# A change to a kernel

A Trainium2 kernel in raw Bass. Each change is traced through the code before it is run; then its result is given, and at the end why.

## The inputs

From the reference program:

~~~python
kernel_name = 'mk_early_fusion_embed_d1_tok_img512_r4_fb93b4'
~~~

The reference program's inputs, by name, type and shape:

~~~text
x: float32 [16, 1, 128, 128]
x_txt: int32 [16, 77]
mask_BS_f1_0: float32 [16, 77]
L0_tok_W1_w: float32 [128, 256]
L0_tok_W1_b: float32 [128]
L0_tok_W1_sw: float32 [128, 256]
L0_tok_W1_sb: float32 [128]
L0_tok_W2_w: float32 [128, 256]
L0_tok_W2_b: float32 [128]
L0_tok_W2_sw: float32 [128, 256]
L0_tok_W2_sb: float32 [128]
L0_tok_W3_w: float32 [128, 128]
L0_tok_W3_b: float32 [128]
L0_tok_eps_in1: float32 [256]
L0_tok_eps_out1: float32 [128]
L0_tok_eps_in2: float32 [256]
L0_tok_eps_out2: float32 [128]
L0_txt_item_emb: float32 [100001, 128]
L0_txt_pos_emb: float32 [200, 128]
L0_txt_Wq: float32 [4, 128, 128]
L0_txt_bq: float32 [4, 128]
L0_txt_Wk: float32 [4, 128, 128]
L0_txt_bk: float32 [4, 128]
L0_txt_Wv: float32 [4, 128, 128]
L0_txt_bv: float32 [4, 128]
L0_txt_Wo: float32 [4, 128, 128]
L0_txt_bo: float32 [4, 128]
L0_txt_ln1_g: float32 [4, 128]
L0_txt_ln1_b: float32 [4, 128]
L0_txt_ln2_g: float32 [4, 128]
L0_txt_ln2_b: float32 [4, 128]
L0_txt_W1: float32 [4, 128, 512]
L0_txt_b1: float32 [4, 512]
L0_txt_W2: float32 [4, 512, 128]
L0_txt_b2: float32 [4, 128]
L0_txt_lnf_g: float32 [128]
L0_txt_lnf_b: float32 [128]
L0_attn_w_qkv: float32 [384, 128]
L0_attn_b_qkv: float32 [384]
L0_attn_w_u: float32 [128, 128]
L0_attn_b_u: float32 [128]
L0_attn_w_out: float32 [128, 128]
L0_attn_b_out: float32 [128]
L0_ffn_gate_w: float32 [16, 128]
L0_ffn_expert_bias: float32 [16]
L0_ffn_shared_gate_up: float32 [256, 128]
L0_ffn_shared_down: float32 [128, 128]
L0_ffn_expert_gate_up: float32 [16, 256, 128]
L0_ffn_expert_down: float32 [16, 128, 128]
~~~

## The kernel

This version passes the check below. Parts that the changes do not touch are left out, as marked.

~~~python
from contextlib import ExitStack
import numpy as np
import concourse.bass as bass
from concourse import mybir
F32 = mybir.dt.float32
F32R = mybir.dt.float32r
BF16 = mybir.dt.bfloat16
I32 = mybir.dt.int32
U32 = mybir.dt.uint32
ALU = mybir.AluOpType
ACT = mybir.ActivationFunctionType
AX = mybir.AxisListType
P = 128
D = 128
B = 16
NH, HD = 8, 16
VW = HD + 1
LAYERS = 4
S_IMG, S_TXT = 64, 77
S_ALL = S_IMG + S_TXT
K_JOINT = S_ALL // 2 + 1
IMG_TILES = B * S_IMG // P
TXT_TOKENS = B * S_TXT
TXT_TILES = -(-TXT_TOKENS // P)
TILES = IMG_TILES + TXT_TILES
LAST_ROWS = TXT_TOKENS - (TXT_TILES - 1) * P
COLS = TILES * P
T0 = IMG_TILES * P
FF = 4
E = 16
CHUNK_TILES = 3
CHUNK = CHUNK_TILES * P
CHUNKS = TILES // CHUNK_TILES
EW = 3 * D
STAGE = 4
EPS = 1e-5
FAR = -1e30
Q_SCALE = 1.0 / np.sqrt(HD)
EXP_CAP = 30.0
IMG_GROUPS = [(0, 4), (4, 4)]
TXT_GROUPS = [(8, 4), (12, 3), (15, 3)]
ALL_GROUPS = IMG_GROUPS + TXT_GROUPS
NG = len(TXT_GROUPS)
NI = len(IMG_GROUPS)
NA = len(ALL_GROUPS)
OUT_GROUPS = [(0, 4), (8, 4), (4, 2), (12, 3), (6, 2), (15, 3)]
NO = len(OUT_GROUPS)
OUT_EARLY = 4
ROUTE_TILES = [t for t0, nt in OUT_GROUPS for t in range(t0, t0 + nt)]
ROUTE_PARTS = [(0, sum(nt for _, nt in OUT_GROUPS[:OUT_EARLY])), (sum(nt for _, nt in OUT_GROUPS[:OUT_EARLY]), TILES)]
LOGIT_BANKS, GATE_BANKS = (6, 4), (0, 1, 2, 3, 5, 7)
TXT_SPARE = {11: (8, 2, 2), 12: (10, 2, 2)}
ALL_SPARE = {22: (0, 2, 4), 23: (2, 2, 4), 24: (8, 2, 4), 25: (10, 2, 4), 30: (4, 2, 6), 31: (12, 2, 6), 32: (14, 1, 6)}
TOK_STEPS = {3: 0, 4: 1}
TOK_TILES = IMG_TILES // LAYERS
TXT_ADDS = len(TXT_SPARE) + 2
ADDS = TXT_ADDS + NG
SPARE_COL = NH * VW
QK_ORDER = [("T", 0), ("QK", 0), ("T", 1), ("V", 0), ("QK", 1), ("T", 2), ("V", 1), ("QK", 2), ("V", 2)]
FFN_ORDER = ([(0, 0), ("O", 2), (0, 1), ("T", 1), (0, 2), (0, 3), (1, 0), (1, 1), ("T", 2), (1, 2), (1, 3), ("W", 0),
              ("I", 0)]
             + [(2, f) for f in range(FF)] + [("W", 1), ("W", 2)])
JOINT_ORDER = [("T", 0), ("T", 1), ("QKU", 0), ("QKU", 1), ("T", 2), ("T", 3), ("QKU", 2), ("V", 0), ("T", 4), ("V", 1),
               ("QKU", 3), ("V", 2), ("QKU", 4), ("V", 3)]
Q_BANKS, K_BANKS, V_BANKS = (6, 4, 1), (7, 0, 2), (6, 4, 5, 7)
T1_BANKS, T2_BANKS = (2, 3, 5), (1, 0, 1)
OUT_BANKS = (0, 1, 2, 3, 5, 7)
HIDDEN_BANKS, W2_BANKS = (2, 3, 5, 6, 7), (4, 0, 1)
TOK_BANK = 5
C_ID, C_CAUSAL, C_JOINT, C_MASKL, C_HEAD, C_POS = 0, 128, 205, 276, 353, 361
C_IOTA = 489
C_ALL = 505
PAD_ROW = 96
V_G1, V_B1, V_BQ, V_BK, V_G2, V_B2, V_BF = 0, 1, 2, 3, 4, 5, 6
V_ALL = 10
R_BV, R_BO, R_B2 = 0, 128, 256
JV_BQ, JV_BK, JV_BU = 0, 1, 2
JR_BV, JR_BO, JR_W3B, JR_FG, JR_FB, JR_EB = 0, 128, 256, 384, 512, 640
JR_ALL = 656
class Unit:
    def __init__(self, nq, nk, qcol, kslot, vals, mask_l, mask_r, c_off, kexp_no):
        self.nq, self.nk, self.qcol, self.kslot, self.vals = nq, nk, qcol, kslot, vals
        self.mask_l, self.mask_r, self.c_off, self.kexp_no = mask_l, mask_r, c_off, kexp_no
def norm_no(l, k):
    return l * (2 * NG + 1) + k
class Passed:
    def __init__(self, l):
        self.l = l
    def __call__(self, k):
        return self.l * B + k
    def group(self, g):
        return self.l * (B // 4) + g
    def values(self):
        return self.l * 4 + 4
def build(nc, a, out):
    ctx = ExitStack()
    with ctx:
        def sb(name, shape, dt=F32):
            return ctx.enter_context(nc.sbuf_tensor(name, shape, dt))
        def sem(name):
            return ctx.enter_context(nc.semaphore(name))
        const = sb("const", [P, C_ALL])
        ident = const[:, C_ID:C_ID + P]
        ident_bf = sb("ident_bf", [P, P], BF16)
        mask_l_bf = sb("mask_l_bf", [P, S_TXT], BF16)
        txt_mask = sb("txt_mask", [P, B, S_TXT], BF16)
        joint_mask = sb("joint_mask", [P, K_JOINT], BF16)
        pad_col = sb("pad_col", [P, B])
        pad_col1 = sb("pad_col1", [P, B])
        head_mask = const[:, C_HEAD:C_HEAD + NH]
        eps_t = sb("eps_t", [P, TILES])
        half_t = sb("half_t", [P, TILES])
        x_tok = sb("x_tok", [P, TILES, D])
        x_norm = sb("x_norm", [P, TILES, D])
        hT = sb("hT", [P, COLS])
        qT = sb("qT", [P, COLS])
        kT = sb("kT", [P, COLS])
        uT = sb("uT", [P, COLS])
        ctxT = sb("ctxT", [P, COLS])
        stats = sb("stats", [P, TILES, 6])
        mv = sb("mv", [P, TILES, 2])
        wait_carrier = sb("wait_carrier", [1, 1])
        table_carrier = sb("table_carrier", [1, 1])
        veps = sb("veps", [P, TILES])
        rstd = sb("rstd", [P, TILES])
        k_exp = sb("k_exp", [P, 2, NH * S_TXT])
        v_joint = sb("v_joint", [P, B, NH, VW])
        probs = sb("probs", [P, 2, 2, 4 * S_TXT])
        probsT = sb("probsT", [P, 2, 2, 4 * S_TXT])
        pad_in = probsT[:].rearrange("p a b k -> p (a b k)")
        neg_max = sb("neg_max", [P, 2, NH])
        r_den = sb("r_den", [P, NH])
        ctx_sb_t = sb("ctx_sb_t", [P, 2, D])
        jw = sb("jw", [P, 5 * D])
        jvec = sb("jvec", [P, 3])
        jrow = sb("jrow", [P, JR_ALL])
        idx = sb("idx", [P, TXT_TILES], I32)
        w_gate = sb("w_gate", [P, E])
        select = sb("select", [P, E, P], F32R)
        gateT = sb("gateT", [P, COLS], F32R)
        top8 = sb("top8", [P, TILES, 8])
        place = sb("place", [P, TILES, 8], U32)
        gsum = sb("gsum", [P, TILES])
        oT_t = sb("oT_t", [P, CHUNK])
        slots = qT[:].rearrange("p (k s t) -> p k s t", k=3, s=2)
        silu_t, su_t, hg_t = slots[:, 0], slots[:, 1], slots[:, 2]
        def after_keys(k):
            n = TILES * E
            return kT[:, k * n:(k + 1) * n].rearrange("p (t e) -> p t e", t=TILES)
        aff, route, route2, route3 = (after_keys(k) for k in range(4))
        with ExitStack() as early:
            def sbe(name, shape, dt=F32):
                return early.enter_context(nc.sbuf_tensor(name, shape, dt))
            v_txt = sbe("v_txt", [P, B, NH, VW])
            gelu_t = sbe("gelu_t", [P, 2, FF, 512])
            w_qkv_t = sbe("w_qkv_t", [P, 3 * D])
            w_o_t = sbe("w_o_t", [P, D])
            w_1_t = sbe("w_1_t", [P, FF * D])
            w_2_t = sbe("w_2_t", [P, FF, D])
            vec = sbe("vec", [P, V_ALL])
            row = sbe("row", [P, 3 * D])
            patches = sbe("patches", [P, 2, T0])
            tok_w = sbe("tok_w", [P, 2, 2, D])
            tok_sw = sbe("tok_sw", [P, 2, 2, D])
            tok_w3 = sbe("tok_w3", [P, D])
            tok_b = sbe("tok_b", [P, 4])
            noise = sbe("noise", [P, 6 + 2 * D])
            noise_abs = sbe("noise_abs", [P, 6 + 2 * D])
            noise_root = sbe("noise_root", [P, 6 + 2 * D])
            noise_sign = sbe("noise_sign", [P, 6 + 2 * D])
            tok_bn = sbe("tok_bn", [P, 2])
            gate_t = sbe("gate_t", [P, TOK_TILES * P])
            inner_t = sbe("inner_t", [P, TOK_TILES * P])
            cap_t = sbe("cap_t", [P, TOK_TILES * P])
            exp_t = sbe("exp_t", [P, TOK_TILES * P])
            ratio_t = sbe("ratio_t", [P, TOK_TILES * P])
            mid_t = sbe("mid_t", [P, TOK_TILES * P])
            img_t = sbe("img_t", [P, TOK_TILES, D])
            img_stats = sbe("img_stats", [P, TOK_TILES, 6])
            img_mv = sbe("img_mv", [P, TOK_TILES, 2])
            img_veps = sbe("img_veps", [P, TOK_TILES])
            img_rstd = sbe("img_rstd", [P, TOK_TILES])
            pos_b = sbe("pos_b", [P, D])
        w_stage = sb("w_stage", [P, STAGE, EW])
        w_hi = sb("w_hi", [P, E + 1, EW], F32R)
        w_lo = sb("w_lo", [P, E + 1, EW], F32R)
        h_hi = sb("h_hi", [P, COLS], F32R)
        h_lo = sb("h_lo", [P, COLS], F32R)
        hg_hi = sb("hg_hi", [P, 2, CHUNK], F32R)
        hg_lo = sb("hg_lo", [P, 2, CHUNK], F32R)
        gates = sb("gates", [P, TILES, 2 * E], F32R)
        ps = ctx.enter_context(nc.psum_tensor("ps", [P, 8, 512], F32))
        s_const = sem("s_const")
        s_tokin = sem("s_tokin")
        s_idx = sem("s_idx")
        s_txtin = sem("s_txtin")
        s_pos = sem("s_pos")
        s_gather = [sem(f"s_gather{g}") for g in range(NG)]
        s_joint = sem("s_joint")
        s_gate = sem("s_gate")
        s_expert = [sem(f"s_expert{k}") for k in range(STAGE)]
        whi_sb = sem("whi_sb")
        wlo_sb = sem("wlo_sb")
        hhi_sb = sem("hhi_sb")
        hlo_sb = sem("hlo_sb")
        hghi_sb = sem("hghi_sb")
        hglo_sb = sem("hglo_sb")
        s_wqkv, s_wo, s_w1, s_w2 = sem("s_wqkv"), sem("s_wo"), sem("s_w1"), sem("s_w2")
        s_vec, s_row = sem("s_vec"), sem("s_row")
        s_zero = sem("s_zero")
        s_masks = sem("s_masks")
        s_dve = sem("s_dve")
        s_act = sem("s_act")
        noise_ready = sem("noise_ready")
        tokw_ready = sem("tokw_ready")
        tok_psum = sem("tok_psum")
        tok_taken = sem("tok_taken")
        tok_cap = sem("tok_cap")
        tok_exp = sem("tok_exp")
        tok_num = sem("tok_num")
        tok_den = sem("tok_den")
        tok_rec = sem("tok_rec")
        tok_part = sem("tok_part")
        tok_mid = sem("tok_mid")
        embedded = sem("embedded")
        x_upd = sem("x_upd")
        ln_stats = sem("ln_stats")
        ln_mv = sem("ln_mv")
        ln_eps = sem("ln_eps")
        ln_rstd = sem("ln_rstd")
        xn_ready = sem("xn_ready")
        xT_psum = sem("xT_psum")
        hT_sb = sem("hT_sb")
        q_psum, k_psum, v_psum, u_psum = sem("q_psum"), sem("k_psum"), sem("v_psum"), sem("u_psum")
        q_sb, k_sb, v_sb, u_sb = sem("q_sb"), sem("k_sb"), sem("v_sb"), sem("u_sb")
        kexp_sb = sem("kexp_sb")
        bias_added = sem("bias_added")
        scores_psum = sem("scores_psum")
        max_sb = sem("max_sb")
        shifted_sb = sem("shifted_sb")
        probs_sb = sem("probs_sb")
        pT_psum = sem("pT_psum")
        pT_sb = sem("pT_sb")
        o_psum = sem("o_psum")
        rden_sb = sem("rden_sb")
        ctx_sb = sem("ctx_sb")
        c_psum = sem("c_psum")
        ctxT_sb = sem("ctxT_sb")
        wo_psum = sem("wo_psum")
        w1_psum = sem("w1_psum")
        gelu_sb = sem("gelu_sb")
        w2_psum = sem("w2_psum")
        silu_ctx = sem("silu_ctx")
        gated_sb = sem("gated_sb")
        gained = sem("gained")
        txt_done = sem("txt_done")
        x_joint = sem("x_joint")
        lg_psum = sem("lg_psum")
        aff_sb = sem("aff_sb")
        gates_sb = sem("gates_sb")
        gT_psum = sem("gT_psum")
        gT_sb = sem("gT_sb")
        g_psum, up_psum, gb_psum = sem("g_psum"), sem("up_psum"), sem("gb_psum")
        silu_sb = sem("silu_sb")
        su_sb = sem("su_sb")
        hg_sb = sem("hg_sb")
        d_psum = sem("d_psum")
        oT_sb = sem("oT_sb")
        oT_psum = sem("oT_psum")
        final_sb = sem("final_sb")
        s_out = sem("s_out")
        def kview(slot, nk):
            return k_exp[:, slot, 0:NH * nk].rearrange("p (h k) -> p h k", h=NH)
        def text_units():
            return [Unit(S_TXT, S_TXT, T0 + b * S_TXT, kview(b % 2, S_TXT), v_txt[:, b],
                         mask_l_bf[0:PAD_ROW + 1, :], txt_mask[0:PAD_ROW + 1, b, :],
                         (b % 4) * S_TXT, b) for b in range(B)]
        def joint_units():
            units = []
            for b in range(B):
                keys = kview(b % 2, K_JOINT)
                units.append(Unit(S_IMG, S_IMG, b * S_IMG, keys, v_joint[:, b], ident_bf[0:S_IMG, :],
                                  txt_mask[0:S_IMG, 0, 0:S_IMG], (b % 2) * S_IMG, b))
                units.append(Unit(S_TXT, K_JOINT, T0 + b * S_TXT, keys, v_joint[:, b], ident_bf[0:S_TXT, :],
                                  joint_mask[0:S_TXT, :], 2 * S_IMG + (b % 2) * S_TXT, b))
            return units
        def scores_at(i, u):
            s = 2 * (i % 2)
            return ps[0:u.nq, s:s + 2, 0:4 * u.nk]
        def attend_pe(pe, units, at, kexp_at, spare, project, added, before=lambda i: None,
                      after=lambda i: None):
            n = len(units)
            for i in range(n + 3):
                if i < n:
                    u = units[i]
                    pe.wait_ge(kexp_sb, kexp_at(u.kexp_no + 1))
                    if i >= 2:
                        pe.wait_ge(shifted_sb, at(i - 1))
                    for half in range(2):
                        s = 2 * (i % 2) + half
                        dst = ps[0:u.nq, s, 0:4 * u.nk]
                        nc.tensor.matmul(dst, qT[:, u.qcol:u.qcol + u.nq],
                                         u.kslot[:, 4 * half:4 * half + 4, 0:u.nk],
                                         start=True, stop=False, skip_group_check=True)
                        last = nc.tensor.matmul(dst, u.mask_l[:, 0:u.nq],
                                                u.mask_r.unsqueeze(1).broadcast_to([u.mask_r.shape[0], 4, u.nk]),
                                                start=False, stop=True, skip_group_check=True)
                    last.then_inc(scores_psum, 1)
                before(i)
                if i == 1:
                    pe.wait_ge(v_sb, at.values() - 1)
                if i == 2:
                    pe.wait_ge(v_sb, at.values())
                if 0 <= i - 1 < n:
                    u, j = units[i - 1], i - 1
                    pe.wait_ge(probs_sb, at(j + 1))
                    if j >= 1:
                        pe.wait_ge(pT_sb, at(j))
                    for h in range(NH):
                        last = nc.tensor.transpose(
                            ps[0:u.nk, 4 + h // 4, (h % 4) * u.nq:(h % 4 + 1) * u.nq],
                            probs[0:u.nq, j % 2, h // 4, (h % 4) * u.nk:(h % 4 + 1) * u.nk],
                            ident[0:u.nq, 0:u.nq])
                    last.then_inc(pT_psum, 1)
                if 0 <= i - 2 < n:
                    u, j = units[i - 2], i - 2
                    if j >= 1:
                        pe.wait_ge(ctx_sb, at(j))
                    if i - 1 in spare:
                        added(i - 1)
                    if i in spare:
                        project(i)
                    pe.wait_ge(pT_sb, at(j + 1))
                    for h in range(NH):
                        last = nc.tensor.matmul(
                            ps[0:u.nq, 6, h * VW:(h + 1) * VW],
                            probsT[0:u.nk, j % 2, h // 4, (h % 4) * u.nq:(h % 4 + 1) * u.nq],
                            u.vals[0:u.nk, h, :], start=True, stop=True)
                    last.then_inc(o_psum, 1)
                after(i)
                if 0 <= i - 3 < n:
                    u, j = units[i - 3], i - 3
                    pe.wait_ge(ctx_sb, at(j + 1))
                    if j % 4 == 0 and j >= 4:
                        pe.wait_ge(ctxT_sb, at.group(j // 4))
                    nc.tensor.transpose(ps[:, 7, u.c_off:u.c_off + u.nq], ctx_sb_t[0:u.nq, j % 2, :],
                                        ident[0:u.nq, 0:u.nq]).then_inc(c_psum, 1)
        def attend_act(act, units, at, evict_ctx, beside=lambda i: None):
            n = len(units)
            for i in range(n + 3):
                if 0 <= i - 1 < n:
                    u, j = units[i - 1], i - 1
                    act.wait_ge(pT_psum, at(j + 1))
                    if j >= 2:
                        act.wait_ge(o_psum, at(j - 1))
                    nc.scalar.activation(probsT[0:u.nk, j % 2, :, 0:4 * u.nq], ps[0:u.nk, 4:6, 0:4 * u.nq],
                                         ACT.Copy).then_inc(pT_sb, 1)
                if i < n:
                    u = units[i]
                    act.wait_ge(shifted_sb, at(i + 1))
                    nc.scalar.activation(probs[0:u.nq, i % 2, :, 0:4 * u.nk], probs[0:u.nq, i % 2, :, 0:4 * u.nk],
                                         ACT.Exp).then_inc(probs_sb, 1)
                if 0 <= i - 3 < n and (i - 3) % 4 == 3:
                    act.wait_ge(c_psum, at(i - 2))
                    evict_ctx((i - 3) // 4)
                beside(i)
        def attend_dve(dve, units, at, beside):
            n = len(units)
            for i in range(n + 2):
                if i < n:
                    u = units[i]
                    dve.wait_ge(scores_psum, at(i + 1))
                    nc.vector.tensor_reduce(
                        neg_max[0:u.nq, i % 2, :].rearrange("p (a h) -> p a h", a=2),
                        scores_at(i, u).rearrange("p a (h k) -> p a h k", h=4),
                        AX.X, ALU.max, negate=True).then_inc(max_sb, 1)
                    dve.wait_ge(max_sb, at(i + 1))
                    if i >= 2:
                        dve.wait_ge(pT_psum, at(i - 1))
                    nc.vector.tensor_tensor(
                        probs[0:u.nq, i % 2, :, 0:4 * u.nk].rearrange("p a (h k) -> p a h k", h=4),
                        scores_at(i, u).rearrange("p a (h k) -> p a h k", h=4),
                        neg_max[0:u.nq, i % 2, :].rearrange("p (a h) -> p a h", a=2).unsqueeze(3)
                        .broadcast_to([u.nq, 2, 4, u.nk]), ALU.add).then_inc(shifted_sb, 1)
                if 0 <= i - 2 < n:
                    u, j = units[i - 2], i - 2
                    dve.wait_ge(o_psum, at(j + 1))
                    o = ps[0:u.nq, 6, 0:NH * VW].rearrange("p (h w) -> p h w", h=NH)
                    nc.vector.reciprocal(r_den[0:u.nq, :], o[:, :, HD]).then_inc(rden_sb, 1)
                    dve.wait_ge(rden_sb, at(j + 1))
                    if j >= 2:
                        dve.wait_ge(c_psum, at(j - 1))
                    nc.vector.tensor_tensor(
                        ctx_sb_t[0:u.nq, j % 2, :].rearrange("p (h w) -> p h w", h=NH), o[:, :, 0:HD],
                        r_den[0:u.nq, :].unsqueeze(2).broadcast_to([u.nq, NH, HD]),
                        ALU.mult).then_inc(ctx_sb, 1)
                beside(i)
        def spread_keys(slot, nk, parts):
            at, dst = 0, kview(slot, nk)
            for col, n in parts:
                last = nc.gpsimd.tensor_tensor(
                    dst[:, :, at:at + n], kT[:, col:col + n].unsqueeze(1).broadcast_to([P, NH, n]),
                    head_mask.unsqueeze(2).broadcast_to([P, NH, n]), ALU.mult)
                at += n
            last.then_inc(kexp_sb, 1)
        def tile_stats(t0, nt):
            for t in range(t0, t0 + nt):
                last = nc.vector.bn_stats(stats[:, t, :], x_tok[:, t, :])
            return last
        def norm_moments(dve, group, n):
            t0, nt = group
            dve.wait_ge(ln_stats, n)
            nc.vector.memset(wait_carrier[:], 0.0)
            for t in range(t0, t0 + nt):
                last = nc.vector.bn_aggr(mv[:, t, :], stats[:, t, :])
            last.then_inc(ln_mv, 1)
        def norm_apply(dve, group, n):
            t0, nt = group
            dve.wait_ge(ln_rstd, n)
            for t in range(t0, t0 + nt):
                last = nc.vector.tensor_scalar(x_norm[:, t, :], x_tok[:, t, :], mv[:, t, 0:1],
                                               rstd[:, t:t + 1], ALU.subtract, ALU.mult)
            last.then_inc(xn_ready, 1)
        def norm_root(pool, group, n):
            s = slice(group[0], group[0] + group[1])
            pool.wait_ge(ln_mv, n)
            nc.gpsimd.tensor_tensor(veps[:, s], mv[:, s, 1], eps_t[:, s], ALU.add).then_inc(ln_eps, 1)
            pool.wait_ge(ln_eps, n)
            nc.gpsimd.tensor_tensor(rstd[:, s], veps[:, s], half_t[:, s], ALU.pow).then_inc(ln_rstd, 1)
        def norm_transpose(pe, group, n, bank):
            t0, nt = group
            pe.wait_ge(xn_ready, n)
            for t in range(t0, t0 + nt):
                last = nc.tensor.transpose(ps[:, bank, (t - t0) * P:(t - t0 + 1) * P], x_norm[:, t, :], ident)
            last.then_inc(xT_psum, 1)
        def group_cols(group):
            return slice(group[0] * P, (group[0] + group[1]) * P)
        def bank_cols(bank, group, col=0):
            return ps[:, bank, col:col + group[1] * P].rearrange("p (t d) -> p t d", t=group[1])
        def project_tokens(weights, src, t0, nt, b, col=0):
            for t in range(t0, t0 + nt):
                last = nc.tensor.matmul(ps[:, b, col + (t - t0) * P:col + (t - t0 + 1) * P], src[:, t * P:(t + 1) * P],
                                        weights, start=True, stop=True)
            return last
        def row_of(r, n, rows=P):
            return r[0:rows].unsqueeze(1).broadcast_to([rows, n, r.shape[1]])
        block = ctx.enter_context(nc.Block())
        @block.sync
        def _(sp):
            sp.dma_start(idx[:, 0:TXT_TILES - 1],
                         a["tokens"]).then_inc(s_idx, 16)
            sp.dma_start(idx[0:LAST_ROWS, TXT_TILES - 1:TXT_TILES],
                         a["tokens_end"]).then_inc(s_idx, 16)
            sp.dma_start(const[:], a["const"]).then_inc(s_const, 16)
            sp.dma_start(pad_in[PAD_ROW:PAD_ROW + 1, :], a["pad_row"]).then_inc(s_txtin, 16)
            sp.dma_start(pad_col[0:S_TXT, :], a["pad_col"]).then_inc(s_txtin, 16)
            n9 = (TXT_TILES - 1) * P
            sp.dma_start(x_norm[:, IMG_TILES:TILES - 1, :],
                         a["pos"][0:n9, :].rearrange("(t p) d -> p t d", p=P)).then_inc(s_pos, 16)
            sp.dma_start(x_norm[0:LAST_ROWS, TILES - 1, :], a["pos"][n9:TXT_TOKENS, :]).then_inc(s_pos, 16)
            sp.dma_start(w_qkv_t[:], a["w_qkv"][0:P, :]).then_inc(s_wqkv, 16)
            sp.dma_start(vec[:], a["vec"][0:P, :]).then_inc(s_vec, 16)
            sp.dma_start(row[:], a["row"][0:1, :].broadcast_to([P, 3 * D])).then_inc(s_row, 16)
            sp.dma_start(patches[:].rearrange("p c t -> p (c t)"), a["patches"]).then_inc(s_tokin, 16)
            sp.dma_start(w_o_t[:], a["w_o"][0:P, :]).then_inc(s_wo, 16)
            sp.dma_start(w_1_t[:], a["w_1"][0:P, :]).then_inc(s_w1, 16)
            sp.dma_start(w_2_t[:].rearrange("p f d -> p (f d)"), a["w_2"][0:P, :]).then_inc(s_w2, 16)
            with sp.Fori(1, LAYERS) as l:
                lo = l * P
                sp.wait_ge(v_psum, l * 4)
                sp.dma_start(w_qkv_t[:], a["w_qkv"][bass.ds(lo, P), :]).then_inc(s_wqkv, 16)
                sp.wait_ge(wo_psum, l * TXT_ADDS)
                sp.dma_start(w_o_t[:], a["w_o"][bass.ds(lo, P), :]).then_inc(s_wo, 16)
                sp.wait_ge(w1_psum, l * (NG * FF))
                sp.dma_start(w_1_t[:], a["w_1"][bass.ds(lo, P), :]).then_inc(s_w1, 16)
                sp.wait_ge(gelu_sb, l * (NG * FF))
                sp.dma_start(vec[:], a["vec"][bass.ds(lo, P), :]).then_inc(s_vec, 16)
                sp.wait_ge(bias_added, l * (1 + NG))
                sp.dma_start(row[:], a["row"][bass.ds(l, 1), :].broadcast_to([P, 3 * D])).then_inc(s_row, 16)
                sp.wait_ge(w2_psum, l * NG)
                sp.dma_start(w_2_t[:].rearrange("p f d -> p (f d)"), a["w_2"][bass.ds(lo, P), :]
                             ).then_inc(s_w2, 16)
            sp.wait_ge(w2_psum, LAYERS * NG)
            sp.wait_ge(bias_added, LAYERS * (1 + NG))
            for e in range(E + 1):
                if e >= STAGE:
                    sp.wait_ge(wlo_sb, e - STAGE + 1)
                    sp.wait_ge(whi_sb, e - STAGE + 1)
                sp.dma_start(w_stage[:, e % STAGE, :], a["w_exp"][e * P:(e + 1) * P, :]
                             ).then_inc(s_expert[e % STAGE], 16)
            with sp.Fori(0, CHUNKS) as c:
                sp.wait_ge(final_sb, c + 2)
                sp.dma_start(out[bass.ds(c * CHUNK, CHUNK), :].rearrange("(t p) d -> p t d", p=P),
                             x_tok[:, bass.ds(c * CHUNK_TILES, CHUNK_TILES), :]).then_inc(s_out, 16)
            sp.wait_ge(s_out, 16 * CHUNKS)
        @block.gpsimd
        def _(pool):
            nc.gpsimd.memset(x_tok[:, TILES - 1, :], 0.0).then_inc(s_zero, 1)
            pool.wait_ge(s_idx, 32)
            pool.wait_ge(s_zero, 1)
            for t in range(TXT_TILES):
                rows = P if t < TXT_TILES - 1 else LAST_ROWS
                pool.indirect_dma_start(
# ... lines 504 to 511 left out
            nc.gpsimd.memset(ctxT[:, T0 + TXT_TOKENS:COLS], 0.0).then_inc(s_zero, 1)
            nc.gpsimd.memset(v_joint[:], 1.0).then_inc(s_zero, 1)
            nc.gpsimd.memset(gateT[:].bitcast(F32), 0.0).then_inc(s_zero, 1)
            pool.wait_ge(s_zero, 6)
# ... lines 516 to 561 left out
            for b in range(B):
                if b == 0:
                    pool.wait_ge(k_sb, LAYERS * NG + NA)
                if b >= 2:
                    pool.wait_ge(scores_psum, LAYERS * B + 2 * (b - 1))
                spread_keys(b % 2, K_JOINT, [(b * S_IMG, S_IMG), (T0 + b * S_TXT, K_JOINT - S_IMG)])
                if b == 3:
                    pool.wait_ge(xn_ready, base + NG)
# ... lines 570 to 601 left out
        def _(act):
# ... lines 603 to 617 left out
            def text_ctx(g):
                w = 4 * S_TXT
                nc.scalar.activation(ctxT[:, T0 + g * w:T0 + (g + 1) * w], ps[:, 7, 0:w],
                                     ACT.Copy).then_inc(ctxT_sb, 1)
            def joint_ctx(g):
                wi, wt = 2 * S_IMG, 2 * S_TXT
                nc.scalar.activation(ctxT[:, g * wi:(g + 1) * wi], ps[:, 7, 0:wi], ACT.Copy)
                nc.scalar.activation(ctxT[:, T0 + g * wt:T0 + (g + 1) * wt], ps[:, 7, wi:wi + wt],
                                     ACT.Copy).then_inc(ctxT_sb, 1)
            def norm_out(group, n, bank, gain=None, shift=None):
                act.wait_ge(xT_psum, n)
                dst, src = hT[:, group_cols(group)], ps[:, bank, 0:group[1] * P]
                if gain is None:
                    ins = nc.scalar.activation(dst, src, ACT.Copy)
                else:
                    ins = nc.scalar.activation(dst, src, ACT.Identity, bias=shift, scale=gain)
                ins.then_inc(hT_sb, 1)
            with act.Fori(0, LAYERS) as l:
# ... lines 636 to 645 left out
                def text_beside(i):
                    if i == 17:
                        norm_out(TXT_GROUPS[0], l * (2 * NG) + (NG + 1), T2_BANKS[0],
                                 vec[:, V_G2:V_G2 + 1], vec[:, V_B2:V_B2 + 1])
                    if i == 5:
                        act.wait_ge(tok_cap, l + 1)
                        nc.scalar.activation(exp_t[:], cap_t[:], ACT.Exp).then_inc(tok_exp, 1)
# ... lines 653 to 681 left out
            def silu_context(groups, ctx_groups):
                act.wait_ge(ctxT_sb, LAYERS * 4 + ctx_groups)
                for group in groups:
                    s = group_cols(group)
                    nc.scalar.activation(hT[:, s], ctxT[:, s], ACT.Silu).then_inc(silu_ctx, 1)
            def joint_beside(i):
                if i == 19:
                    silu_context(OUT_GROUPS[0:2], 4)
                if i == 27:
                    silu_context(OUT_GROUPS[2:4], 6)
                if i >= 2 and i % 2 == 0:
                    e = i // 2 - 1
                    act.wait_ge(s_expert[e % STAGE], 16 * (e // STAGE + 1))
                    nc.scalar.activation(w_hi[:, e, :], w_stage[:, e % STAGE, :], ACT.Copy).then_inc(whi_sb, 1)
# ... lines 696 to 699 left out
            def affinities(part):
                r0, r1 = ROUTE_PARTS[part]
                act.wait_ge(lg_psum, part + 1)
                nc.scalar.activation(kT[:, r0 * E:r1 * E], ps[:, LOGIT_BANKS[part], r0 * E:r1 * E],
                                     ACT.Sigmoid).then_inc(aff_sb, 1)
# ... lines 705 to 719 left out
            with act.Fori(0, CHUNKS // 2) as c:
                for p in range(n + 4):
# ... lines 722 to 733 left out
                    if p >= 3 and (p - 3) % (E + 1) == E:
# ... lines 735 to 738 left out
                        nc.scalar.activation(oT_t[:], ps[:, 6 + k, 0:CHUNK], ACT.Copy).then_inc(oT_sb, 1)
        @block.tensor
        def _(pe):
            pe.wait_ge(s_const, 16)
            pe.wait_ge(s_masks, 1)
            with pe.Fori(0, LAYERS) as l:
                pe.wait_ge(s_wqkv, l * 16 + 16)
                def values(j):
                    if j == 0:
                        pe.wait_ge(q_sb, l * NG + 1)
                    if j == 1:
                        pe.wait_ge(q_sb, l * NG + 2)
                        pe.wait_ge(hT_sb, l * (2 * NG) + 2)
                    for b in range(4 * j, 4 * j + 4):
                        col = T0 + b * S_TXT
                        last = nc.tensor.matmul(ps[0:S_TXT, V_BANKS[j], (b % 4) * D:(b % 4 + 1) * D],
                                                hT[:, col:col + S_TXT], w_qkv_t[:, 2 * D:3 * D],
                                                start=True, stop=True)
                    last.then_inc(v_psum, 1)
                for what, g in QK_ORDER:
# ... lines 759 to 766 left out
                    rhs = hT[:, t0 * P:(t0 + nt) * P]
                    nc.tensor.matmul(ps[:, Q_BANKS[g], 0:nt * P], w_qkv_t[:, 0:D], rhs,
                                     start=True, stop=True).then_inc(q_psum, 1)
                    nc.tensor.matmul(ps[:, K_BANKS[g], 0:nt * P], w_qkv_t[:, D:2 * D], rhs,
                                     start=True, stop=True).then_inc(k_psum, 1)
                pe.wait_ge(q_sb, l * NG + NG)
                pe.wait_ge(k_sb, l * NG + NG)
                def added(i):
                    if i in TOK_STEPS:
                        pe.wait_ge(tok_taken, l * 3 + (TOK_STEPS[i] + 1))
                    else:
                        pe.wait_ge(x_upd, l * ADDS + (1 + list(TXT_SPARE).index(i)))
                def project(i):
                    if i in TOK_STEPS:
# ... lines 781 to 785 left out
                        for m in range(2):
                            at = SPARE_COL + m * P
                            for h in range(2):
                                last = nc.tensor.matmul(ps[:, 6, at:at + P], tok_w[:, m, h, :],
                                                        patches[:, h, tok], start=(h == 0), stop=(h == 1))
                        last.then_inc(tok_psum, 1)
# ... lines 792 to 796 left out
                def project_second(i):
                    if i == 1:
                        values(3)
                    if i == 16:
                        pe.wait_ge(ctxT_sb, l * 4 + 3)
                        project_tokens(w_o_t[:], ctxT, TXT_GROUPS[1][0], TXT_GROUPS[1][1], 0).then_inc(wo_psum, 1)
                def transpose_first(i):
                    if i == 17:
                        norm_transpose(pe, TXT_GROUPS[0], norm_no(l, NG + 1), T2_BANKS[0])
# ... lines 806 to 808 left out
                for what, f in FFN_ORDER:
# ... lines 810 to 818 left out
                    elif what == "W":
# ... lines 820 to 823 left out
                        for t in range(nt):
                            for k in range(FF):
                                last = nc.tensor.matmul(ps[:, W2_BANKS[f], t * P:(t + 1) * P],
                                                        gelu_t[:, f % 2, k, t * P:(t + 1) * P], w_2_t[:, k, :],
                                                        start=(k == 0), stop=(k == FF - 1))
                        last.then_inc(w2_psum, 1)
                    else:
                        (t0, nt), j = TXT_GROUPS[what], what * FF + f
                        pe.wait_ge(hT_sb, l * (2 * NG) + (NG + what + 1))
                        if j >= 5:
                            pe.wait_ge(gelu_sb, l * (NG * FF) + (j - 4))
                        nc.tensor.matmul(ps[:, HIDDEN_BANKS[j % 5], 0:nt * P], w_1_t[:, f * D:(f + 1) * D],
                                         hT[:, t0 * P:(t0 + nt) * P], start=True, stop=True
                                         ).then_inc(w1_psum, 1)
# ... lines 838 to 841 left out
            def joint_values(j):
                pe.wait_ge(hT_sb, hbase + (3, 4, 4, 5)[j])
                for b in range(4 * j, 4 * j + 4):
                    s = slice((b % 4) * D, (b % 4 + 1) * D)
                    nc.tensor.matmul(ps[0:S_IMG, 1 + j, s], hT[:, b * S_IMG:(b + 1) * S_IMG],
                                     jw[:, 2 * D:3 * D], start=True, stop=True)
                    col = T0 + b * S_TXT
                    last = nc.tensor.matmul(ps[S_IMG:K_JOINT, 1 + j, s], hT[:, col:col + K_JOINT - S_IMG],
                                            jw[:, 2 * D:3 * D], start=True, stop=True)
                last.then_inc(v_psum, 1)
            for what, g in JOINT_ORDER:
# ... lines 853 to 861 left out
                for m, b, psum_sem, sb_sem in ((0, 5, q_psum, q_sb), (1, 6, k_psum, k_sb), (3, 7, u_psum, u_sb)):
                    if g >= 1:
                        before = 0 if m == 3 else LAYERS * NG
                        pe.wait_ge(sb_sem, before + g)
                    nc.tensor.matmul(ps[:, b, 0:nt * P], jw[:, m * D:(m + 1) * D], rhs,
                                     start=True, stop=True).then_inc(psum_sem, 1)
            pe.wait_ge(q_sb, LAYERS * NG + NA)
# ... lines 869 to 871 left out
            def added_joint(i):
                pe.wait_ge(x_joint, 1 + list(ALL_SPARE).index(i))
            def project_joint(i):
                t0, nt, ctx_groups = ALL_SPARE[i]
                pe.wait_ge(gated_sb, 2 if ctx_groups == 4 else 4)
                project_tokens(jw[:, 4 * D:5 * D], uT, t0, nt, 6, SPARE_COL).then_inc(wo_psum, 1)
            attend_pe(pe, joint_units(), Passed(LAYERS), lambda k: LAYERS * B + k, ALL_SPARE, project_joint,
                      added_joint)
            def logits(part):
                r0, r1 = ROUTE_PARTS[part]
                for r in range(r0, r1):
                    t = ROUTE_TILES[r]
                    last = nc.tensor.matmul(ps[:, LOGIT_BANKS[part], r * E:(r + 1) * E], hT[:, t * P:(t + 1) * P],
                                            w_gate[:], start=True, stop=True)
                last.then_inc(lg_psum, 1)
# ... lines 887 to 902 left out
            for g, (t0, nt) in enumerate(OUT_GROUPS):
                if g in (0, OUT_EARLY):
                    pe.wait_ge(gates_sb, 1 if g == 0 else 2)
                for k in range(nt):
                    r = ROUTE_TILES.index(t0 + k)
                    last = nc.tensor.transpose(ps[0:2 * E, GATE_BANKS[g], k * P:(k + 1) * P],
                                               gates[:, r, :].bitcast(F32), ident)
                last.then_inc(gT_psum, 1)
# ... lines 911 to 913 left out
            n = 2 * (E + 1)
            def split_product(dst, w, e, x_hi, x_lo, start=True, stop=True):
                nc.tensor.matmul(dst, w_lo[:, e, w * D:(w + 1) * D], x_hi, start=start, stop=False)
                nc.tensor.matmul(dst, w_hi[:, e, w * D:(w + 1) * D], x_hi, start=False, stop=False)
                return nc.tensor.matmul(dst, w_hi[:, e, w * D:(w + 1) * D], x_lo, start=False, stop=stop)
            with pe.Fori(0, CHUNKS // 2) as c:
                for p in range(n + 4):
                    k, e = divmod(p, E + 1)
                    if p < n:
# ... lines 923 to 931 left out
                        if e < E:
                            if p >= 2:
                                pe.wait_ge(hg_sb, c * n + (p - 1))
                            nc.tensor.matmul(ps[:, 4 + p % 2, 0:CHUNK], select[:, e, :], gateT[:, tok],
                                             start=True, stop=True).then_inc(gb_psum, 1)
                    if 0 <= p - 2 < n:
# ... lines 938 to 944 left out
                    if p >= 4 and (p - 4) % (E + 1) == E:
                        kj = (p - 4) // (E + 1)
                        pe.wait_ge(oT_sb, c * 2 + (kj + 1))
                        for t in range(CHUNK_TILES):
                            last = nc.tensor.transpose(ps[:, 6 + kj, t * P:(t + 1) * P],
                                                       oT_t[:, t * P:(t + 1) * P], ident)
                        last.then_inc(oT_psum, 1)
        @block.vector
        def _(dve):
            chain = [0]
            def link(ins):
                chain[0] += 1
                ins.then_inc(s_dve, 1)
                dve.wait_ge(s_dve, chain[0])
            dve.wait_ge(s_const, 16)
            dve.wait_ge(s_txtin, 32)
            nc.vector.tensor_copy(ident_bf[:], ident)
            nc.vector.tensor_copy(mask_l_bf[:], const[:, C_MASKL:C_MASKL + S_TXT])
            nc.vector.tensor_copy(joint_mask[:], const[:, C_JOINT:C_JOINT + K_JOINT])
            nc.vector.tensor_copy(txt_mask[0:PAD_ROW], row_of(const[:, C_CAUSAL:C_CAUSAL + S_TXT], B, PAD_ROW))
            r = slice(PAD_ROW, PAD_ROW + 1)
            nc.vector.tensor_scalar(txt_mask[r].rearrange("p b k -> p (b k)"), pad_in[r, :], 0.0, FAR,
                                    ALU.is_equal, ALU.mult)
            link(nc.vector.tensor_scalar(pad_col1[0:S_TXT, :], pad_col[0:S_TXT, :], 0.0, -1.0,
# ... lines 969 to 976 left out
            for g, (t0, nt) in enumerate(TXT_GROUPS):
# ... lines 978 to 981 left out
                else:
                    m = slice(t0, TILES - 1)
                    nc.vector.tensor_tensor(x_tok[:, m, :], x_tok[:, m, :], x_norm[:, m, :], ALU.add)
                    last = nc.vector.tensor_tensor(x_tok[0:LAST_ROWS, TILES - 1, :], x_tok[0:LAST_ROWS, TILES - 1, :],
# ... lines 986 to 1007 left out
            def take_stats(tiles, n, group_done):
                dve.wait_ge(x_upd, n)
                last = tile_stats(*tiles)
                if group_done:
                    last.then_inc(ln_stats, 1)
            def tokenize(i, l):
                if i in (3, 4):
                    k = i - 3
                    dve.wait_ge(tok_psum, l * 3 + (k + 1))
                    for m, dst in enumerate((gate_t, inner_t)):
                        last = nc.vector.tensor_scalar(dst[:, k * P:(k + 1) * P],
                                                       ps[:, 6, SPARE_COL + m * P:SPARE_COL + (m + 1) * P],
                                                       tok_bn[:, m:m + 1], None, ALU.add)
                    last.then_inc(tok_taken, 1)
                if i == 4:
                    dve.wait_ge(tok_taken, l * 3 + 2)
                    nc.vector.tensor_scalar(cap_t[:], gate_t[:], EXP_CAP, None, ALU.min).then_inc(tok_cap, 1)
            def image_mid(l):
                dve.wait_ge(tok_exp, l + 1)
                nc.vector.scalar_tensor_tensor(ratio_t[:], exp_t[:], 2.0, exp_t[:], ALU.add, ALU.mult).then_inc(tok_num, 1)
                dve.wait_ge(tok_num, l + 1)
                nc.vector.tensor_scalar(exp_t[:], ratio_t[:], 2.0, None, ALU.add).then_inc(tok_den, 1)
                dve.wait_ge(tok_den, l + 1)
                nc.vector.reciprocal(cap_t[:], exp_t[:]).then_inc(tok_rec, 1)
                dve.wait_ge(tok_rec, l + 1)
                dve.wait_ge(tok_part, l * 2 + 2)
                nc.vector.tensor_tensor(mid_t[:], ratio_t[:], cap_t[:], ALU.mult).then_inc(tok_mid, 1)
# ... lines 1035 to 1051 left out
            def image_apply(l):
                dve.wait_ge(ln_rstd, norm_no(l, 2 * NG + 1))
                for t in range(TOK_TILES):
                    last = nc.vector.tensor_scalar(x_norm[:, bass.ds(l * TOK_TILES + t, 1), :],
                                                   img_t[:, t:t + 1, :], img_mv[:, t, 0:1],
                                                   img_rstd[:, t:t + 1], ALU.subtract, ALU.mult)
                last.then_inc(xn_ready, 1)
            with dve.Fori(0, LAYERS) as l:
                dve.wait_ge(s_row, l * 16 + 16)
                dve.wait_ge(s_vec, l * 16 + 16)
                def take_values(j):
                    dve.wait_ge(v_psum, l * 4 + (j + 1))
                    nc.vector.tensor_tensor(
                        v_txt[0:S_TXT, 4 * j:4 * j + 4, :, 0:HD],
                        ps[0:S_TXT, V_BANKS[j], :].rearrange("p (b h w) -> p b h w", b=4, w=HD),
                        row[0:S_TXT, R_BV:R_BV + D].rearrange("p (h w) -> p h w", w=HD).unsqueeze(1)
                        .broadcast_to([S_TXT, 4, NH, HD]), ALU.add).then_inc(v_sb, 1)
                for what, g in QK_ORDER:
                    if what == "QK":
                        dve.wait_ge(q_psum, l * NG + (g + 1))
                        nc.vector.tensor_scalar(qT[:, group_cols(TXT_GROUPS[g])],
                                                ps[:, Q_BANKS[g], 0:TXT_GROUPS[g][1] * P],
                                                vec[:, V_BQ:V_BQ + 1], float(Q_SCALE), ALU.add, ALU.mult
# ... lines 1075 to 1077 left out
                def second_norm(k):
                    return norm_no(l, NG + k)
                def text_beside(i):
                    if i == 1:
                        take_values(3)
                    tokenize(i, l)
                    add_context(i)
# ... lines 1085 to 1131 left out
            def joint_q(g):
                group = ALL_GROUPS[g]
                dve.wait_ge(q_psum, LAYERS * NG + g + 1)
                nc.vector.tensor_scalar(qT[:, group_cols(group)], ps[:, 5, 0:group[1] * P],
                                        jvec[:, JV_BQ:JV_BQ + 1], float(Q_SCALE), ALU.add, ALU.mult
                                        ).then_inc(q_sb, 1)
# ... lines 1138 to 1144 left out
            def joint_moments(g):
                if g >= 1:
                    dve.wait_ge(txt_done, g)
                tile_stats(*TXT_GROUPS[g]).then_inc(ln_stats, 1)
                norm_moments(dve, TXT_GROUPS[g], base + g + 1)
# ... lines 1150 to 1157 left out
            for what, j in JOINT_ORDER:
# ... lines 1159 to 1163 left out
                nc.vector.tensor_tensor(
                    v_joint[0:K_JOINT, 4 * j:4 * j + 4, :, 0:HD],
                    ps[0:K_JOINT, 1 + j, :].rearrange("p (b h w) -> p b h w", b=4, w=HD),
                    jrow[0:K_JOINT, JR_BV:JR_BV + D].rearrange("p (h w) -> p h w", w=HD).unsqueeze(1)
# ... lines 1168 to 1204 left out
            def routing(part):
                r0, r1 = ROUTE_PARTS[part]
                m, nt = slice(r0, r1), r1 - r0
                dve.wait_ge(aff_sb, part + 1)
                link(nc.vector.tensor_tensor(route[:, m], aff[:, m], row_of(jrow[:, JR_EB:JR_EB + E], nt), ALU.add))
# ... lines 1210 to 1263 left out
_NAMES = ["const", "tokens", "tokens_end", "noise_cols", "noise_rows", "tok_w", "tok_sw", "tok_w3", "tok_b", "patches",
          "pad_row", "pad_col", "pos", "item_emb", "w_qkv", "w_o", "w_1", "w_2", "vec", "row", "jw", "jvec",
          "jrow", "w_exp", "w_gate"]
def constants():
# ... lines 1268 to 1270 left out
    c[:S_TXT, C_CAUSAL:C_CAUSAL + S_TXT] = np.where(j > i, FAR, 0.0)
    i, j = S_IMG + np.arange(S_TXT)[:, None], np.arange(K_JOINT)[None, :]
    c[:S_TXT, C_JOINT:C_JOINT + K_JOINT] = np.where((j <= i) & (i + j <= S_ALL), 0.0, FAR)
    c[:S_TXT, C_MASKL:C_MASKL + S_TXT] = np.eye(S_TXT)
    c[PAD_ROW, C_MASKL:C_MASKL + S_TXT] = 1.0
    c[np.arange(P), C_HEAD + np.arange(P) // HD] = 1.0
    pos = np.arange(S_IMG, dtype=np.float32)[:, None]
    div = np.exp(np.arange(0, D, 2, dtype=np.float32) * np.float32(-np.log(10000.0) / D))
    ang = (pos * div).astype(np.float32)
    pe = np.stack([np.sin(ang), np.cos(ang)], axis=-1).reshape(S_IMG, D)
    c[:, C_IOTA:C_IOTA + E] = np.arange(E)
    c[:, C_POS:C_POS + D] = np.tile(pe, (P // S_IMG, 1))
    return c
def kernel(**inputs):
# ... lines 1285 to 1287 left out
    def t(name):
        return f[name]
    def halves(w):
        return w.T.reshape(2, P, D).transpose(1, 0, 2)
    def col(name, n=1):
        return t(name).reshape(n, P).T
# ... lines 1294 to 1333 left out
    for name in _NAMES:
        v = np.ascontiguousarray(arrays[name])
        given["in_" + name] = v
        aps[name] = nc.dram_tensor("in_" + name, v.shape, mybir.dt.from_np(v.dtype), kind="ExternalInput").ap()
    out = nc.dram_tensor("out_tokens", (COLS, D), F32, kind="ExternalOutput").ap()
    build(nc, aps, out)
    got = _run(nc, [given], core_ids=[0]).results[0]["out_tokens"]
    return np.concatenate([got[:T0].reshape(B, S_IMG, D), got[T0:T0 + TXT_TOKENS].reshape(B, S_TXT, D)], axis=1)
~~~

## The check

Each version is built for the chip and then run in the instruction-level simulator with its race detector on. The run must end, and the outputs must be finite and agree with the reference within bounds. A version can fail by a data race, a semaphore race, a deadlock, NaN or inf, wrong values, a read of memory that it has not written, or a refusal by the build. The simulator fills memory that was never written with NaN and refuses most reads of bytes that still belong to an earlier tile. The race detector takes semaphore waits and drains, with what follows from them, as order. Queue order serves between TensorE's matmuls and transposes, except in the row-tile case below; on another engine it does not order a compute instruction's write after an earlier compute instruction's read, whatever the distance. It also counts as data races, when nothing orders them, two engines on one PSUM bank and 32-partition quadrant, reads included; two matmuls from different row tiles of one tiling mode into one bank and quadrant; and two Pool instructions in which different Q7 cores both read or both write the same 16 partitions, the cores being counted from each operand's start partition. A wait on an engine's compute instruction covers its earlier compute instructions. Most reads of SBUF or PSUM bytes last written under another tensor's name are refused, padding included.

## Change 1, to the kernel above

~~~diff
--- before.py
+++ after.py
@@ -299,8 +299,9 @@
                     for half in range(2):
                         s = 2 * (i % 2) + half
                         dst = ps[0:u.nq, s, 0:4 * u.nk]
-                        nc.tensor.matmul(dst, qT[:, u.qcol:u.qcol + u.nq],
-                                         u.kslot[:, 4 * half:4 * half + 4, 0:u.nk],
+                        f = slice(64 * half, 64 * half + 64)
+                        nc.tensor.matmul(dst, qT[f, u.qcol:u.qcol + u.nq],
+                                         u.kslot[f, 4 * half:4 * half + 4, 0:u.nk],
                                          start=True, stop=False, skip_group_check=True)
                         last = nc.tensor.matmul(dst, u.mask_l[:, 0:u.nq],
                                                 u.mask_r.unsqueeze(1).broadcast_to([u.mask_r.shape[0], 4, u.nk]),
~~~

### Trace

1. The diff has one hunk, in `attend_pe`, shared by text and joint attention. The score matmul's two operands get the partition slice `f = slice(64 * half, 64 * half + 64)`. `qT[f, ...]` and `u.kslot[f, ...]` now contract over 64 partitions instead of 128. The destination `ps[0:u.nq, s, 0:4 * u.nk]` in banks 0 to 3, the mask matmul, the flags and the semaphores are unchanged.

2. Do the dropped partitions matter to the sum? `spread_keys` multiplies `kT` by `head_mask`, and `c[np.arange(P), C_HEAD + np.arange(P) // HD] = 1.0` with HD = 16 gives head h the partitions 16h to 16h+15. Half 0 takes heads 0 to 3, whose nonzero rows are 0 to 63. Half 1 takes heads 4 to 7, rows 64 to 127. The skipped rows are exact zeros, so the products agree.

3. Are the operands legal? Both start at partition 0 for half 0 and at 64 for half 1, which are allowed row starts. Both operands have 64 partitions. The output has at most 4 * 77 = 308 fp32 columns in one bank. For joint text units it has 4 * 71 = 284. The bytes come from the same writers, behind the same `kexp_sb` wait, so nothing unwritten is read.

4. The row tile now depends on `half`. The Trainium skill's PSUM page says that TensorE writes from different row tiles of one tiling mode into one bank and quadrant collide, with wrong sums or an error. The check says that queue order does not serve across them. The matmuls that share a bank therefore need a look.

5. Text units: nq = nk = 77 and `mask_l_bf[0:PAD_ROW + 1, :]` has 97 rows. For i = 0, half 0, bank 0 gets a 64-row matmul at row 0, then a 97-row one, which needs the whole 128-row array. Half 1 gives bank 1 a 64-row matmul at row 64, then the 97-row one. The pairs differ in tiling mode, so they are not two row tiles of one mode. At i = 1 banks 2 and 3 repeat this. At i = 2 bank 1 is again written from row 64, after `shifted_sb`. At i = 15 the banks are 2 and 3, the same pattern. Each bank keeps a single 64-row tile position, so the text loop shows no clash.

6. Joint text units, odd i: `ident_bf[0:S_TXT, :]` has 77 rows, again a 128-row tile. Banks 2 and 3 look like step 5.

7. Joint image units, even i: `Unit(S_IMG, S_IMG, b * S_IMG, keys, v_joint[:, b], ident_bf[0:S_IMG, :], txt_mask[0:S_IMG, 0, 0:S_IMG], ...)`. Here nq = 64 and the mask matmul has 64 rows at partition 0. Unit i = 0, half 0: the score matmul at row 0 with 64 rows and 64 output columns goes to bank 0, then the mask matmul at row 0 in the same mode goes to bank 0. Same tile, so queue order holds.

8. Unit i = 0, half 1: the score matmul reads `qT[64:128, 0:64]`, row tile 64, M = 64, into `ps[0:64, 1, 0:256]`. The mask matmul follows at once from row tile 0, 64 rows, M = 64, into the same `ps[0:64, 1, 0:256]`. Both sit in a 64-row, 64-column mode, and both touch bank 1, quadrants 0 and 1.

9. Does a line separate the two? Between them stands only the `last = nc.tensor.matmul(...)` call. The increment `last.then_inc(scores_psum, 1)` comes after both halves, and no `pe.wait_ge` stands between. Before the change the score matmul used all 128 rows, so it was not a row tile of the mask's mode. Now the pair is two row tiles of one mode on one bank, ordered by nothing.

10. The pattern recurs for every image unit, i = 0, 2, up to 30, always bank 1. The middle one, i = 14, has only the `shifted_sb` wait ahead of both halves, which does not reach between the pair. Could half 0 against half 1 clash as well? They use banks 0 and 1, which are separate.

11. Remaining places: vector reads of scores wait on `scores_psum`, incremented by half 1's mask matmul. PE matmuls complete in program order by the TensorE page, and a wait covers the engine's earlier instructions. Transposes into banks 4 and 5, and o and c in banks 6 and 7, are untouched. The left-out parts of `project` and `constants` do not bear on the pair in step 8.

12. Weighing: values and operands close, and the text layers show no clash. The image unit's second half puts a row-64 score matmul and a row-0 mask matmul of one tiling mode into bank 1 with no wait. That is certain on every schedule, and no earlier fault was found. The forecast is a data race, first met at joint unit 0.

Verdict before the run: it fails with a data race (chance of passing: 5 in 100).

### Result

The version failed with a data race.

~~~text
PsumBankConflict: PSUM bank conflict (core 0): PE WRITE(ps) and the earlier PE WRITE(ps) both use PSUM bank 1, partitions 0-31, and nothing orders them: the earlier instruction is PE instruction #1868 and engine PE is only synchronized with PE instructions through #1865. PSUM collision: two Tensor Engine matmuls from different row tiles (stationary operands at SBUF partitions 64 and 0, tiling mode 64x64) write the same PSUM bank quadrant (partitions 0-63 and 0-63) without ordering. The PE array runs different row tiles of one tiling mode concurrently; on trn2 this is NRT error 1004 (PSUM_COLLISION) at 4 or more fp32 columns per matmul and silently wrong sums at 1-2 columns.
Prior Instruction I-2388 :  PE Matmult out=[dt.float32@ps_set+512:[[4096, 64], [1, 256]]] in=[dt.float32@k_exp_set+79132:[[1232, 64], [71, 4], [1, 64]], dt.float32@qT_set+147456:[[2304, 64], [1, 64]]] start_tensor_calc=True stop_tensor_calc=False tile_size=(64, 64) tile_position=(64, 0) 
Current Instruction I-2389 :  PE Matmult out=[dt.float32@ps_set+512:[[4096, 64], [1, 256]]] in=[dt.bfloat16@txt_mask_set:[[1232, 64], [0, 4], [1, 64]], dt.bfloat16@ident_bf_set:[[128, 64], [1, 64]]] start_tensor_calc=False stop_tensor_calc=True tile_size=(64, 64) tile_position=(0, 0)  update:S[scores_psum]++1
~~~

## Trying a fix

Step 8 found it: the earlier matmul at tile position (64, 0) is the half 1 score, the current one at (0, 0) the mask, both in mode 64x64 on bank 1. A mask of 77 rows leaves that mode, as in odd units.

~~~diff
--- before.py
+++ after.py
@@ -280,6 +280,6 @@
             for b in range(B):
                 keys = kview(b % 2, K_JOINT)
-                units.append(Unit(S_IMG, S_IMG, b * S_IMG, keys, v_joint[:, b], ident_bf[0:S_IMG, :],
-                                  txt_mask[0:S_IMG, 0, 0:S_IMG], (b % 2) * S_IMG, b))
+                units.append(Unit(S_IMG, S_IMG, b * S_IMG, keys, v_joint[:, b], ident_bf[0:S_TXT, :],
+                                  txt_mask[0:S_TXT, 0, 0:S_IMG], (b % 2) * S_IMG, b))
                 units.append(Unit(S_TXT, K_JOINT, T0 + b * S_TXT, keys, v_joint[:, b], ident_bf[0:S_TXT, :],
                                   joint_mask[0:S_TXT, :], 2 * S_IMG + (b % 2) * S_TXT, b))
~~~

With 77 rows the mask matmul takes all 128 array rows, so no two row tiles of one mode share bank 1. Rows 64 to 76 of `ident_bf[:, 0:64]` are zero, and the causal mask there is a finite, written zero, so the scores stay the same. The risk is a check that also objects across modes; the text units, which mix modes in this way, ran before the reported pair without a message. Chance of passing: 92 in 100.

The patched version passed the check.

The run confirms that the reported conflict is gone and the values hold; it does not show chip behaviour, as the patched version was not run on a chip. The patch cures the fault: it adds no wait and keeps both halves of the contraction. It gives up only the 64-row mask of the image units. The zeros in rows 64 to 76 rest on left-out lines of `constants`, so they are likely, and the passing values agree.

## Why change 1 failed

The Trainium skill's PSUM page gives the rule: TensorE writes from different row tiles of one tiling mode into one bank and quadrant collide. In the original kernel the score matmul contracted over all 128 partitions, so it and the mask matmul were not row tiles of one mode, and queue order served. On a chip the failing version would meet error 1004, by that page and the message.

The trace in hindsight. The forecast was right, and step 8 decided it. Step 9 correctly found no wait between the two matmuls, but the `last = nc.tensor.matmul(...)` call does not stand between them, as it says: that call is the mask matmul itself.

Step 10 has one false detail: "has only the `shifted_sb` wait ahead of both halves". `pe.wait_ge(kexp_sb, kexp_at(u.kexp_no + 1))` also stands there. Neither wait separates the pair, so the finding stands. Its count holds: the image units are the even i from 0 to 30, always bank 1 for half 1.

The passing run of the patched version supports steps 2, 5 and 6: the half contraction gives values within bounds, and a 64-row matmul beside a 97- or 77-row one is not reported. It settles this for the check alone.

To carry over. When a change slices the contraction of a matmul or moves its start partition, compare its row tile and tiling mode with those of every other matmul into the same bank and quadrant that no wait orders against it, for each operand shape the shared helper receives.
